# A change to a kernel

A Trainium2 kernel in raw Bass for eight cores. Each change is traced through the code before it is run; then its result is given, and at the end why.

## The inputs

The reference program's inputs, by name, type and shape, before any split over the cores:

~~~text
x: float32 [4, 256, 128]
ctx_768: float32 [4, 256, 96]
L0_xattn_ln1_g: float32 [128]
L0_xattn_ln1_b: float32 [128]
L0_xattn_ln2_g: float32 [128]
L0_xattn_ln2_b: float32 [128]
L0_xattn_ln3_g: float32 [128]
L0_xattn_ln3_b: float32 [128]
L0_xattn_sa_wq: float32 [128, 1024]
L0_xattn_sa_wk: float32 [128, 1024]
L0_xattn_sa_wv: float32 [128, 1024]
L0_xattn_sa_wo: float32 [1024, 128]
L0_xattn_sa_bo: float32 [128]
L0_xattn_ca_wq: float32 [128, 1024]
L0_xattn_ca_wk: float32 [96, 1024]
L0_xattn_ca_wv: float32 [96, 1024]
L0_xattn_ca_wo: float32 [1024, 128]
L0_xattn_ca_bo: float32 [128]
L0_xattn_ff_w1: float32 [128, 1024]
L0_xattn_ff_b1: float32 [1024]
L0_xattn_ff_w2: float32 [512, 128]
L0_xattn_ff_b2: float32 [128]
L1_xattn_ln1_g: float32 [128]
L1_xattn_ln1_b: float32 [128]
L1_xattn_ln2_g: float32 [128]
L1_xattn_ln2_b: float32 [128]
L1_xattn_ln3_g: float32 [128]
L1_xattn_ln3_b: float32 [128]
L1_xattn_sa_wq: float32 [128, 128]
L1_xattn_sa_bq: float32 [128]
L1_xattn_sa_wk: float32 [128, 128]
L1_xattn_sa_bk: float32 [128]
L1_xattn_sa_wv: float32 [128, 128]
L1_xattn_sa_bv: float32 [128]
L1_xattn_sa_wo: float32 [128, 128]
L1_xattn_sa_bo: float32 [128]
L1_xattn_ca_wq: float32 [128, 128]
L1_xattn_ca_bq: float32 [128]
L1_xattn_ca_wk: float32 [128, 96]
L1_xattn_ca_bk: float32 [128]
L1_xattn_ca_wv: float32 [128, 96]
L1_xattn_ca_bv: float32 [128]
L1_xattn_ca_wo: float32 [128, 128]
L1_xattn_ca_bo: float32 [128]
L1_xattn_mlp_w1: float32 [512, 128]
L1_xattn_mlp_b1: float32 [512]
L1_xattn_mlp_w2: float32 [128, 512]
L1_xattn_mlp_b2: float32 [128]
~~~

## The kernel

This version passes the check below. Parts that the changes do not touch are left out, as marked.

~~~python
from contextlib import ExitStack
import numpy as np
import concourse.bass as bass
from concourse import mybir
F32 = mybir.dt.float32
F32R = mybir.dt.float32r
ACT = mybir.ActivationFunctionType
ALU = mybir.AluOpType
AX = mybir.AxisListType
CORES = 8
P = 128
BATCHES, S, D, DC = 4, 256, 128, 96
OWN = S * BATCHES // CORES
HEADS = 16
HD0 = 64
SLOT = 32
DF = 512
TT = S // P
EPS = 1e-5
SCALE0, SCALE1 = 64 ** -0.5, 8 ** -0.5
UNITS = [(0, 0, 0), (0, 0, 1), (0, 1, 0), (0, 1, 1), (1, 0, 0), (1, 1, 0)]
BLOCKS = 8
LAST_GATE, LAST_UP = ("gate", 0, TT - 1), ("up", 0, TT - 1)
LN_G, LN_B = 0, 6
FF_B1 = 12
MLP_B1 = 20
MASK = 24
N_COLS = 26
ORDER = {
    "pe": """
        warm00 warm00 warm00 warm00 warm00 warm00 warm00 warm00 ln00 ctx10 warm00 ln01 v12 q00 k00 q01 S00 k01 S01 q02 v00 S02
        k02 S03 v01 T00 v02 q03 S04 k03 S05 k12 T01 T02 S06 v03 S07 T03 T04 k10 S10 PV00 T05 k11 S11 k13 PV01 S12 T06 S13 T07
        PV02 o00 S14 S15 T10 PV03 o01 S16 T11 T12 o02 o03 T13 PV10 v13 PV11 T14 ln10 v10 S17 q20 q21 T15 T16 o10 o11 PV12 S20
        T17 S21 o12 PV13 S22 S23 T20 o13 T21 v11 S24 S25 T22 PV20 ln11 S26 T23 S27 T24 q30 q31 PV21 T25 S30 S31 o20 PV22 S32 S33
        T26 T27 o21 o22 T30 S34 S35 T31 PV23 S36 T32 S37 T33 PV30 T34 T35 o23 PV31 T36 T37 PV32 o30 o31 PV33 ln20 o32 vbias00
        o33 gate00 up00 down00 ln21 warm00 gate01 up01 warm00 warm00 warm00 ln30 down01 k41 k40 q41 ln31 q40 k42 k43 S40 v41 v40
        S41 k50 S42 T40 S43 T41 k51 S44 v50 S45 T42 PV40 T43 S46 R40 vbias01 S47 T44 T45 R41 PV41 R42 T46 T47 PV42 R43 o40 PV43
        o41 o42 o43 warm00 warm00 warm00 warm00 ln40 q50 q51 S50 warm00 warm00 warm00 warm00 S51 S52 T50 S53 T51 R50 S54 T52
        PV50 S55 T53 R51 S56 T54 o50 PV51 S57 T55 o51 T56 R52 warm00 warm00 T57 PV52 warm00 R53 PV53 o52 o53 warm00 warm00
        warm00 warm00 warm00 ln50 up10 warm00 up11 warm00 down10
    """,
    "act": """
        wsplit00 ctx10 wsplit01 v12 wsplit02 q00 k00 q01 wsplit03 k01 S00 q02 S01 v00 k02 S02 v01 S03 v02 q03 k03 S04 k12 S05
        T01 v03 S06 T03 k10 S07 S10 T05 PV00 k11 k13 S11 PV01 S12 T07 S13 PV02 S14 PV03 T11 T13 PV10 v13 S15 S16 PV11 v10 S17
        q21 T15 q20 PV12 T17 S20 S21 PV13 S22 S23 v11 T21 S24 S25 PV20 S26 T23 q30 q31 S27 PV21 T25 S30 S31 PV22 S32 S33 T27 S34
        S35 PV23 T31 S36 T33 S37 PV30 T35 PV31 T37 PV32 PV33 gate00 gate01 k41 k40 q40 q41 k42 k43 v41 S40 S41 v40 k50 S42 S43
        k51 v50 S44 S45 R40 T43 S46 S47 R41 R42 T47 R43 q50 q51 S50 S51 S52 R50 S53 S54 T53 S55 R51 S56 S57 R52 T57 R53 up10
        up11
    """,
    "dve": """
        stat00 stat01 z00 wsplit00 z01 ln00 ctx10 ln01 wsplit01 q00 k00 q01 S00 k01 S01 N00 q02 N01 S02 k02 S03 N02 T00 N03 q03
        S04 k03 S05 N04 k12 T02 N05 S06 S07 scale10 N06 k10 S10 N07 N10 T04 scale11 S11 k11 k13 N11 S12 S13 N12 N13 T06 S14 S15
        N14 T10 T12 add00 S16 stat10 z10 N15 T14 ln10 N16 S17 N17 T16 q20 S20 S21 N20 N21 S22 q21 S23 N22 T20 add10 stat11 S24
        z11 N23 S25 T22 N24 S26 ln11 S27 T24 N25 N26 q30 q31 N27 S30 S31 S32 N30 N31 S33 T26 N32 T30 S34 N33 S35 N34 S36 N35 T32
        S37 N36 N37 T34 T36 add20 stat20 z20 ln20 vbias00 add30 stat21 z21 up00 ln21 down00 stat30 z30 up01 ln30 down01 stat31
        k41 z31 k40 ln31 q41 q40 k42 k43 S40 S41 R40 S42 T40 S43 k50 T41 R41 S44 S45 k51 T42 S46 R42 PV40 vbias01 S47 T44 T45
        R43 PV41 T46 PV42 PV43 add40 stat40 z40 ln40 q50 q51 S50 S51 S52 R50 T50 S53 T51 S54 R51 T52 S55 PV50 S56 T54 R52 PV51
        S57 T55 T56 R53 PV52 PV53 add50 stat50 z50 ln50 down10
    """,
# ... lines 60 to 65 left out
def orders():
    return {engine: [(word[:-2], int(word[-2]), int(word[-1])) for word in words.split()] for engine, words in ORDER.items()}
def splitter(j):
    return "dve" if j < 2 else "pool"
def copier(g):
    if g >= 4 * BLOCKS:
        return "act" if g % 4 == 3 else "dve"
    return "act" if g % 2 else "dve"
def normer(g):
    return "dve" if g >= 4 * BLOCKS - 2 else "pool"
def signals_of(task):
    kind, u, i = task
# ... lines 78 to 86 left out
        engine = copier(BLOCKS * u + i)
        return [("t_ready", "pe", 1), ("t_copied_" + engine, engine, 1)]
    if kind == "N":
        engine = normer(BLOCKS * u + i)
        return [("rd_ready", "dve", 1), ("normed_" + engine, engine, 1)]
    if kind in ("q", "k"):
        return [("side_ready", "pe", 1)] + ([("qk_hi", "act", 1), ("qk_lo", "dve", 1)] if u < 4 else [("qk1_low", "act", 1), ("qk1_ready", "dve", 1)])
    if kind == "S":
        return [("scores_ready", "pe", 1), ("max_done", "dve", 1), ("probs_ready", "act", 1)]
    if kind == "PV":
# ... lines 97 to 111 left out
def slots_of(task):
    kind, u, i = task
    half = i % 2
    return (2 * half, 2 * half + 1), S if (kind, u) == ("k", 5) else P
SIDE = ("ln", "ctx", "q", "k", "v", "vbias", "gate", "up", "down", "R")
def is_side(task):
    return task[0] in SIDE and task != LAST_GATE and not (task[0] == "q" and task[1] >= 4)
def release_of(task):
    kind, u, _ = task
    if kind in ("q", "k"):
        return "qk_lo" if u < 4 else "qk1_ready"
    if kind == "up":
        return "act0_ready" if u == 0 else "act1_ready"
    return {"ln": "h32_ready", "ctx": "c_hi_ready", "v": "v_ready", "vbias": "bias_ready", "gate": "gelu", "down": "x_ready", "R": "r_ready"}[kind]
class Counts:
    def __init__(self, order):
        self.at, self.total, self.bank, self.before = {}, {}, {}, {}
        for engine, tasks in order.items():
# ... lines 130 to 135 left out
        for n, task in enumerate(sides):
            self.bank[task] = n % 2
            self.before[task] = sides[n - 2] if n >= 2 else None
        for kind in ("PV", "o"):
# ... lines 140 to 142 left out
def block_task(kind, g):
    u, b = divmod(g, BLOCKS)
    return (kind, u, b // 2 if kind in ("PV", "R") else b)
def two_before(u, i):
    n = 4 * (u - 4) + i - 2
    return None if n < 0 else (4 + n // 4, n % 4)
def heads_of(u, b):
    return (4 * (b // 2) + b % 2, 4 * (b // 2) + 2 + b % 2) if u < 4 else (2 * b, 2 * b + 1)
def build(nc, x_in, ctx_in, wqk_sa, wq_ca, wk_ca, wv0_sa, wv0_ca, wo0, w1_0, w2_0,
          wqk1_sa, wq1_ca, wk1_ca, wv1_sa, wv1_ca, wo1, w1_1, w2_1, cols_in, qk_bias_in, rows_in, vcols_in, ident_in, out):
    order = orders()
    counts = Counts(order)
    with ExitStack() as ctx:
        def sb(name, shape, dt=F32):
            return ctx.enter_context(nc.sbuf_tensor(name, shape, dt))
# ... lines 158 to 164 left out
        wqk1_sas = sb("wqk1_sa_s", [P, 2, 512])
        wq1_cas, wk1_cas = sb("wq1_ca_s", [P, 512]), sb("wk1_ca_s", [DC, 512])
# ... lines 167 to 170 left out
        cols = sb("cols", [P, N_COLS])
        rows = sb("rows", [P, 6, D])
        vcols = sb("vcols", [P, 2, 4, P])
        ident = sb("ident", [P, P])
        half_neg = sb("half_neg", [P, TT])
        qk_bias = sb("qk_bias", [P, 2 * P + 2 * S])
        ones, unread = sb("ones", [P, P]), sb("unread", [P, 1])
        X = sb("x_res", [P, TT, D])
        stats, mv = sb("stats", [P, TT, 6]), sb("mv", [P, TT, 2])
# ... lines 180 to 184 left out
        C = sb("ctx_tokens", [P, TT, DC])
        c32 = sb("c32", [DC, S])
        c_hi, c_lo = sb("c_hi", [DC, S], F32R), sb("c_lo", [DC, S], F32R)
        q_hi, q_lo, k_hi, k_lo = ([sb(f"{x}_{part}{c}", [P, 8, S], F32R) for c in range(2)] for x in "qk" for part in ("hi", "lo"))
        V0 = [sb(f"v0_{c}", [P, TT, 1024]) for c in range(2)]
        q1 = q_lo[0][:, 4:6, :].rearrange("p a b -> p (a b)").rearrange("p (c q) -> p c q", c=4)
        k1 = [q_lo[0][:, 0:4, :], k_lo[0][:, 0:4, :]]
# ... lines 192 to 198 left out
        neg_max = sb("neg_max", [P, 4, 2])
        den, rd = sb("den", [P, 4, 2]), sb("rd", [P, 4, 2])
        rd_wide, r_rows = sb("rd_wide", [P, 2, 4, SLOT]), sb("r_rows", [P, 2, P])
        gate = sb("gate", [P, 4, P])
        hidden = sb("hidden", [P, 4, P])
        banks = [ctx.enter_context(nc.psum_tensor(f"bank{i}", [P, 512], F32)) for i in range(8)]
        score_bank = banks[0:2]
        t_bank = banks[2:4]
# ... lines 207 to 209 left out
        sem = lambda name: ctx.enter_context(nc.semaphore(name))
        side_ready, scores_ready, t_ready, pv_done, o_part = (
            sem("side_ready"), sem("scores_ready"), sem("t_ready"), sem("pv_done"), sem("o_part"))
# ... lines 213 to 217 left out
        q_scaled = sem("q_scaled")
        qk_hi, qk_lo, qk1_low, qk1_ready, v_ready = sem("qk_hi"), sem("qk_lo"), sem("qk1_low"), sem("qk1_ready"), sem("v_ready")
# ... lines 220 to 224 left out
        gelu, act0_ready, act1_ready = sem("gelu"), sem("act0_ready"), sem("act1_ready")
# ... lines 226 to 228 left out
            qk1_low, qk1_ready, v_ready, max_done, probs_ready, rd_ready, normed_pool, normed_dve, t_copied_act, t_copied_dve,
            o_copied, x_ready, bias_ready, gelu, act0_ready, act1_ready, q_scaled, rd_spread, r_ready, o_scaled)}
        assert set(counts.total) == set(sems)
        consts_set, ones_set, qk_bias_loaded = sem("consts_set"), sem("ones_set"), sem("qk_bias_loaded")
        x_loaded, consts_loaded, rows_loaded, ctx_loaded = sem("x_loaded"), sem("consts_loaded"), sem("rows_loaded"), sem("ctx_loaded")
        wqk_loaded = [sem(f"wqk_sa{j}_loaded") for j in range(4)]
        wk_ca_loaded, wk_ca_hi_loaded, wq_ca_loaded = sem("wk_ca_loaded"), sem("wk_ca_hi_loaded"), sem("wq_ca_loaded")
# ... lines 236 to 247 left out
        def full(t):
            return t[tuple(slice(None) for _ in t.shape)]
        def nth(signal, *task):
            return counts.at[signal.name, task]
        def x_update(n, tt):
            return ("down", 0, tt) if n == 3 else ("add", UNITS.index({1: (0, 0, tt), 2: (0, 1, tt), 4: (1, 0, 0), 5: (1, 1, 0)}[n]), 0)
        def h_of(n, tt):
            return (h_ff if n % 3 == 2 else h32)[:, tt * P:(tt + 1) * P]
        def t_copied(g):
            return sems["t_copied_" + copier(g)]
        def out_of_pv(u):
            return o_copied if u < 4 else o_scaled
        def bank_of(task):
            return side_bank[counts.bank[task]] if is_side(task) else t_bank[task[2]]
        def lows_of(task):
            w = len(slots_of(task)[0]) * slots_of(task)[1]
            return qk1_lows[:, counts.bank[task], 0:w] if is_side(task) else o_un[:, 4 + 2 * task[2]:6 + 2 * task[2], :].rearrange("p a b -> p (a b)")
        def w_lo_ready(j):
            return sems["w_lo_" + splitter(j)]
        def len_of(task):
            return 4 if task[1] >= 2 else 2
        def part_of(task, low):
            kind, u, i = task
            n = len_of(task)
            cross = int(u in (1, 2, 3))
            dst = ((q_hi, q_lo) if kind == "q" else (k_hi, k_lo))[low][cross]
            tokens = slice(0, S) if u < 2 else slice(UNITS[u][2] * P, (UNITS[u][2] + 1) * P)
            return dst[:, n * i:n * (i + 1), tokens]
        with nc.Block() as block:
            @block.sync
            def _(sp):
                sp.dma_start(X[:, :, :], x_in.rearrange("(t p) d -> p t d", p=P)).then_inc(x_loaded, 16)
                sp.dma_start(full(ident), ident_in).then_inc(consts_loaded, 16)
                sp.dma_start(C[:, :, :], ctx_in.rearrange("(t p) d -> p t d", p=P)).then_inc(ctx_loaded, 16)
                sp.dma_start(full(wv0[1]), wv0_ca).then_inc(w_loaded["wv0c"], 16)
                for j in range(1, 4):
                    sp.dma_start(wqk_f[:, j, :, :], wqk_sa[:, j, :, :]).then_inc(wqk_loaded[j], 16)
                sp.dma_start(full(wv0[0]), wv0_sa).then_inc(w_loaded["wv0"], 16)
                sp.dma_start(full(rows), rows_in).then_inc(rows_loaded, 16)
                sp.dma_start(wk_ca_f, wk_ca).then_inc(wk_ca_loaded, 16)
                sp.dma_start(full(wq_ca_s), wq_ca).then_inc(wq_ca_loaded, 16)
                for n in range(4):
                    sp.dma_start(qk_bias[SLOT * n:SLOT * n + 2, :], qk_bias_in[n, :, :]).then_inc(qk_bias_loaded, 16)
                for k in ("wo0", "kv1c", "vb", "ff0", "qkv1", "ff1"):
                    for dst, src in weights[k]:
                        sp.dma_start(full(dst), src).then_inc(w_loaded[k], 16)
                sp.wait_ge(x_ready, nth(x_ready, "down", 1, 0))
                sp.dma_start(out, X[:, 0, :]).then_inc(stored, 16)
                sp.wait_ge(stored, 16)
            @block.gpsimd
            def _(pool):
                nc.gpsimd.memset(half_neg[:, :], -0.5).then_inc(consts_set, 1)
                nc.gpsimd.memset(V1[0][:, :, :, :], 0.0).then_inc(consts_set, 1)
                pool.wait_ge(consts_set, 2)
                for task in order["pool"]:
                    kind, u, i = task
                    if kind == "stat":
                        pool.wait_ge(var_eps, nth(var_eps, *task))
                        nc.gpsimd.tensor_tensor(rstd[:, i:i + 1], ve[:, i:i + 1], half_neg[:, 0:1], ALU.pow).then_inc(rstd_ready, 1)
                        if (u, i) == (0, TT - 1):
                            pool.dma_start(full(wk_ca_hi), wk_ca).then_inc(wk_ca_hi_loaded, 16)
                    elif kind == "z":
                        pool.wait_ge(z_ready, nth(z_ready, *task))
                        if u == 0:
                            pool.wait_ge(rows_loaded, 16)
                        if u in (3, 4):
                            pool.wait_ge(bias_ready, nth(bias_ready, "vbias", 0, u - 3))
                        nc.gpsimd.tensor_tensor(X[:, i, :], X[:, i, :], rows[:, u, :], ALU.add).then_inc(x_bias, 1)
                    elif kind == "wsplit" and u == 0:
                        pool.wait_ge(w_hi_ready, nth(w_hi_ready, *task))
                        nc.gpsimd.tensor_tensor(wqk_lo[:, i, :, :], wqk_f[:, i, :, :], wqk_hi[:, i, :, :].bitcast(F32), ALU.subtract).then_inc(w_lo_pool, 1)
                    elif kind == "wsplit" and u == 1:
                        pool.wait_ge(wk_ca_loaded, 16)
                        pool.wait_ge(wk_ca_hi_loaded, 16)
                        cs = slice(i * 512, (i + 1) * 512)
                        nc.gpsimd.tensor_tensor(wk_ca_lo[:, cs], wk_ca_f[:, cs], wk_ca_hi[:, cs].bitcast(F32), ALU.subtract).then_inc(ca_lo_ready, 1)
                        if i == 1:
                            pool.wait_ge(ca_lo_ready, nth(ca_lo_ready, *task))
                            nc.gpsimd.memset(V1[1][:, :, :, :], 0.0).then_inc(consts_set, 1)
                    elif kind == "N":
                        g = BLOCKS * u + i
                        pool.wait_ge(rd_ready, nth(rd_ready, *task))
                        nc.gpsimd.tensor_tensor(probs[:, g % 4, :, :], probs[:, g % 4, :, :], rd[:, g % 4, :].unsqueeze(2).to_broadcast([P, 2, S]),
                                                ALU.mult).then_inc(normed_pool, 1)
                    elif kind == "R":
                        slot = (BLOCKS * u + 2 * i) % 4
                        pool.wait_ge(rd_ready, nth(rd_ready, *task))
                        if two_before(u, i):
                            pool.wait_ge(side_ready, nth(side_ready, "R", *two_before(u, i)))
                        nc.gpsimd.tensor_copy(rd_wide[:, i % 2, :, :], rd[:, slot:slot + 2, :].rearrange("p a b -> p (a b)").unsqueeze(2)
                                              .to_broadcast([P, 4, SLOT])).then_inc(rd_spread, 1)
            @block.tensor
            def _(pe):
                mm = nc.tensor.matmul
                def side(task):
                    before = counts.before[task]
                    if before is not None:
                        freed = sems[release_of(before)]
                        pe.wait_ge(freed, nth(freed, *before))
                    return side_bank[counts.bank[task]]
                def split_product(o, w_h, w_l, a_h, a_l):
                    mm(o, w_h, a_h, start=True, stop=False)
                    mm(o, w_h, a_l, start=False, stop=False)
                    return mm(o, w_l, a_h, start=False, stop=True)
                blocks_scored = 0
                for task in order["pe"]:
# ... lines 354 to 398 left out
                    elif kind in ("q", "k"):
                        b = side(task) if is_side(task) else bank_of(task)
                        n, tt, which = 3 + UNITS[u][1], i // 2, "qk".index(kind)
                        cs, w = slots_of(task)
                        row = SLOT * (2 * UNITS[u][1] + which)
                        if kind == "q":
                            pe.wait_ge(q_scaled, nth(q_scaled, "scale", 1, u - 4))
                            if (u, i) == (4, LAST_GATE[2]):
                                pe.wait_ge(gelu, nth(gelu, *LAST_GATE))
                            g = BLOCKS * u - 2 + i
                            pe.wait_ge(t_copied(g), nth(t_copied(g), *block_task("T", g)))
                        pe.wait_ge(qk_bias_loaded, 64)
                        half = cs[0] // 2
                        mm(b[:, 0:2 * w], qk_bias[row:row + 2, half * P:(half + 1) * P], qk_bias[row:row + 2, 2 * P + S - w:2 * P + S + w],
                           start=True, stop=False, tile_position=(row, 0))
                        if (kind, u) == ("k", 5):
                            pe.wait_ge(w_loaded["kv1c"], 16 * len(weights["kv1c"]))
                            pe.wait_ge(c32_ready, nth(c32_ready, "ctx", 1, 0))
                            weight, tokens = wk1_cas, c32[:, :]
                        else:
                            pe.wait_ge(w_loaded["qkv1"], 16 * len(weights["qkv1"]))
                            pe.wait_ge(h32_ready, nth(h32_ready, "ln", n, tt))
                            weight, tokens = wq1_cas if u == 5 else wqk1_sas[:, which, :], h_of(n, tt)
                        for j, c in enumerate(cs):
                            last = mm(b[:, j * w:(j + 1) * w], weight[:, c * P:(c + 1) * P], tokens, start=False, stop=(j == 1))
                        last.then_inc(side_ready, 1)
                    elif kind == "v" and u < 2:
                        b = side(task)
# ... lines 427 to 558 left out
                    elif kind == "down":
                        b = side(task)
                        w = (w2_0s, w2_1s)[u]
                        act_ready = (act0_ready, act1_ready)[u]
                        for k in range(4):
                            pe.wait_ge(act_ready, nth(act_ready, "up", 0, i) - 3 + k if u == 0 else nth(act_ready, "up", 1, k // 2) - 1 + k % 2)
                            last = mm(b[:, 0:D], hidden[:, k, :], w[:, k, :], start=(k == 0), stop=(k == 3))
                        last.then_inc(side_ready, 1)
            @block.scalar
            def _(act):
                act.dma_start(wqk_f[:, 0, :, :], wqk_sa[:, 0, :, :]).then_inc(wqk_loaded[0], 16)
                act.dma_start(full(cols), cols_in).then_inc(consts_loaded, 16)
                fn = nc.scalar.activation
                for task in order["act"]:
# ... lines 573 to 578 left out
                    elif kind == "ctx":
                        act.wait_ge(side_ready, nth(side_ready, *task))
                        fn(c32[:, :], b[0:DC, 0:S], ACT.Copy).then_inc(c32_ready, 1)
                        fn(c_hi[:, :], b[0:DC, 0:S], ACT.Copy).then_inc(c_hi_ready, 1)
                    elif kind in ("q", "k") and u < 4:
                        act.wait_ge(side_ready, nth(side_ready, *task))
                        fn(part_of(task, 0), b[:, :].rearrange("p (a c) -> p a c", a=len_of(task)), ACT.Copy, scale=SCALE0 if kind == "q" else 1.0)\
                            .then_inc(qk_hi, 1)
                    elif kind in ("q", "k"):
                        act.wait_ge(side_ready, nth(side_ready, *task))
                        which = "qk".index(kind)
                        if (kind, u) == ("q", 4):
                            act.wait_ge(o_part, nth(o_part, "o", 3, 3))
                        lows = lows_of(task)
                        fn(lows.bitcast(F32R), b[:, 0:lows.shape[1]], ACT.Copy, scale=cols[:, MASK + which:MASK + which + 1]).then_inc(qk1_low, 1)
                    elif kind == "v":
                        act.wait_ge(side_ready, nth(side_ready, *task))
                        if u < 2:
                            tt, half = i % 2, i // 2
                            fn(V0[u][:, tt, half * 512:(half + 1) * 512], b[:, :], ACT.Copy).then_inc(v_ready, 1)
                        else:
                            act.wait_ge(consts_set, 3)
                            tts = slice(i, i + 1) if u == 4 else slice(0, TT)
                            n = tts.stop - tts.start
                            fn(V1[u - 4][:, tts, :, 0:8], b[:, 0:n * P].rearrange("p (t h d) -> p t h d", t=n, d=8), ACT.Copy).then_inc(v_ready, 1)
                    elif kind == "S":
                        g = BLOCKS * u + i
# ... lines 606 to 622 left out
                    elif kind == "PV":
                        act.wait_ge(pv_done, nth(pv_done, *task))
                        if u >= 1:
                            act.wait_ge(o_part, nth(o_part, "o", u - 1, i))
                        fn(o_un[:, 2 * i:2 * i + 2, :].rearrange("p a b -> p (a b)"), pv_bank[:, 0:2 * P], ACT.Copy).then_inc(o_copied, 1)
                    elif kind == "R":
                        act.wait_ge(side_ready, nth(side_ready, *task))
                        if two_before(u, i):
                            act.wait_ge(o_scaled, nth(o_scaled, "PV", *two_before(u, i)))
                        fn(r_rows[:, i % 2, :], b[:, 0:P], ACT.Copy).then_inc(r_ready, 1)
                    elif kind == "gate":
                        act.wait_ge(side_ready, nth(side_ready, *task))
                        if i == 1:
                            act.wait_ge(act0_ready, nth(act0_ready, "up", 0, 0))
                        for c in range(4):
                            k = FF_B1 + 4 + c
                            fn(gate[:, c, :], b[:, c * P:(c + 1) * P], ACT.Gelu, bias=cols[:, k:k + 1]).then_inc(gelu, 1)
                        if i == 1:
                            act.wait_ge(ones_set, 1)
                            fn(unread[:, :], ones[:, 0:1], ACT.Exp)
                    elif kind == "up":
                        act.wait_ge(side_ready, nth(side_ready, *task))
                        for j in range(2):
                            c = 2 * i + j
                            fn(hidden[:, c, :], b[:, j * P:(j + 1) * P], ACT.Gelu, bias=cols[:, MLP_B1 + c:MLP_B1 + c + 1]).then_inc(act1_ready, 1)
            @block.vector
            def _(dve):
                tt_op = nc.vector.tensor_tensor
                nc.vector.memset(ones[:, :], 1.0).then_inc(ones_set, 1)
                for task in order["dve"]:
                    kind, u, i = task
# ... lines 654 to 671 left out
                    elif kind == "ln":
# ... lines 673 to 678 left out
                        if u == 0:
# ... lines 680 to 682 left out
                            dve.wait_ge(h_hi_ready, nth(h_hi_ready, *task))
                            tt_op(lo, h, hi.bitcast(F32), ALU.subtract).then_inc(h_lo_ready, 1)
                    elif kind == "ctx":
                        dve.wait_ge(c_hi_ready, nth(c_hi_ready, *task))
                        tt_op(c_lo[:, :], c32[:, :], c_hi[:, :].bitcast(F32), ALU.subtract).then_inc(c_lo_ready, 1)
                    elif kind in ("q", "k") and u < 4:
                        dve.wait_ge(qk_hi, nth(qk_hi, *task))
                        nc.vector.scalar_tensor_tensor(part_of(task, 1), b[:, :].rearrange("p (a c) -> p a c", a=len_of(task)),
                                                       SCALE0 if kind == "q" else 1.0, part_of(task, 0).bitcast(F32), ALU.mult, ALU.subtract)\
                            .then_inc(qk_lo, 1)
                    elif kind in ("q", "k"):
                        dve.wait_ge(qk1_low, nth(qk1_low, *task))
                        cs, w = slots_of(task)
                        first = i // 2 * P if u == 4 else 0
                        dst = q1[:, cs[0]:cs[1] + 1, :] if kind == "q" else k1[u - 4][:, cs[0]:cs[1] + 1, first:first + w]
                        per_tile = lambda x: x.rearrange("p (c q) -> p c q", c=len(cs))
                        tt_op(dst, per_tile(b[:, 0:len(cs) * w]), per_tile(lows_of(task)), ALU.subtract).then_inc(qk1_ready, 1)
                    elif kind == "S":
                        g = BLOCKS * u + i
                        dve.wait_ge(scores_ready, nth(scores_ready, *task))
                        scores = score_bank[g % 2][:, :].rearrange("p (a b) -> p a b", a=2)
                        nc.vector.tensor_reduce(neg_max[:, g % 4, :], scores, AX.X, ALU.max, negate=True).then_inc(max_done, 1)
                    elif kind == "N":
                        g = BLOCKS * u + i
                        dve.wait_ge(probs_ready, nth(probs_ready, "S", u, i))
                        nc.vector.reciprocal(rd[:, g % 4, :], den[:, g % 4, :]).then_inc(rd_ready, 1)
                        if normer(g) == "dve":
                            dve.wait_ge(rd_ready, nth(rd_ready, *task))
# ... lines 711 to 738 left out
                    elif kind == "down":
                        dve.wait_ge(x_bias, nth(x_bias, "z", 3 * u + 2, i))
                        dve.wait_ge(side_ready, nth(side_ready, *task))
                        tt_op(X[:, i, :], b[:, 0:D], X[:, i, :], ALU.add).then_inc(x_ready, 1)
                    elif kind == "vbias":
                        dve.wait_ge(side_ready, nth(side_ready, *task))
                        dve.wait_ge(rows_loaded, 16)
                        tt_op(rows[:, 3 + i, :], b[:, 0:D], rows[:, 3 + i, :], ALU.add).then_inc(bias_ready, 1)
                    elif kind == "scale":
                        dve.wait_ge(w_loaded["qkv1"], 16 * len(weights["qkv1"]))
                        dve.wait_ge(qk_bias_loaded, 64)
                        row = 2 * SLOT * i
                        for x in ((wqk1_sas[:, 0, :], wq1_cas[:, :])[i], qk_bias[row:row + 2, 0:2 * P]):
                            nc.vector.tensor_scalar(x, x, SCALE1, None, ALU.mult).then_inc(q_scaled, 1)
                    elif kind == "up":
                        for c in range(4):
                            dve.wait_ge(side_ready, nth(side_ready, *task) - (task == LAST_UP and c < 2))
                            dve.wait_ge(gelu, nth(gelu, "gate", 0, i) - 3 + c)
                            k = FF_B1 + c
                            o = pv_bank[:, (c - 2) * P:(c - 1) * P] if task == LAST_UP and c >= 2 else b[:, c * P:(c + 1) * P]
                            nc.vector.scalar_tensor_tensor(hidden[:, c, :], o, cols[:, k:k + 1], gate[:, c, :],
                                                           ALU.add, ALU.mult).then_inc(act0_ready, 1)
def arrange(i):
    f = lambda name: np.asarray(i[name])
    a = {}
    q, k = (f(f"L0_xattn_sa_w{c}").reshape(D, 4, 256) for c in "qk")
    a["wqk_sa"] = np.stack([q, k], 2)
    a["wq_ca"], a["wk_ca"] = f("L0_xattn_ca_wq"), f("L0_xattn_ca_wk")
    a["wv0_sa"], a["wv0_ca"] = f("L0_xattn_sa_wv"), f("L0_xattn_ca_wv")
    a["wo0"] = np.stack([f(f"L0_xattn_{k}_wo").reshape(8, P, D) for k in ("sa", "ca")]).transpose(2, 0, 1, 3)
    a["w1_0"] = f("L0_xattn_ff_w1")
    a["w2_0"] = f("L0_xattn_ff_w2").reshape(4, P, D).transpose(1, 0, 2)
    order = [4 * r + c for c in range(4) for r in range(4)]
    in_slots = (np.arange(4) < 3)[None, :, None, None]
    slots = lambda w: np.where(in_slots, w.reshape(HEADS, 1, 8, -1)[order], np.zeros(1, w.dtype)).reshape(512, -1)
    pad = lambda w: np.concatenate([w.reshape(HEADS, 8, -1), np.zeros((HEADS, SLOT - 8, w.shape[-1] if w.ndim > 1 else 1), w.dtype)], 1).reshape(512, -1)
    q, k = [f(f"L1_xattn_sa_w{c}") for c in "qk"]
    a["wqk1_sa"] = np.stack([slots(q).T, slots(k).T], 1)
    a["wq1_ca"], a["wk1_ca"] = slots(f("L1_xattn_ca_wq")).T, slots(f("L1_xattn_ca_wk")).T
    a["wv1_sa"], a["wv1_ca"] = f("L1_xattn_sa_wv").T, f("L1_xattn_ca_wv").T
    a["wo1"] = np.stack([pad(f(f"L1_xattn_{c}_wo").T).reshape(4, P, D) for c in ("sa", "ca")]).transpose(2, 0, 1, 3)
    a["w1_1"] = f("L1_xattn_mlp_w1").T
    a["w2_1"] = f("L1_xattn_mlp_w2").T.reshape(4, P, D).transpose(1, 0, 2)
    cols = np.zeros((P, N_COLS), np.float32)
    for layer in range(2):
        for n in range(3):
            cols[:, LN_G + layer * 3 + n] = f(f"L{layer}_xattn_ln{n + 1}_g")
            cols[:, LN_B + layer * 3 + n] = f(f"L{layer}_xattn_ln{n + 1}_b")
    cols[:, FF_B1:FF_B1 + 8] = f("L0_xattn_ff_b1").reshape(8, P).T
    cols[:, MLP_B1:MLP_B1 + 4] = f("L1_xattn_mlp_b1").reshape(4, P).T
    for wi, copy in enumerate((2, 1)):
        cols[np.repeat(np.arange(16) % 4 == copy, 8), MASK + wi] = 1
    a["cols"] = cols
    biases = np.stack([slots(f(f"L1_xattn_{c}_b{w}")).reshape(2, 2, P).transpose(1, 0, 2).reshape(2, 2 * P) for c in ("sa", "ca") for w in "qk"])
    a["qk_bias"] = np.concatenate([biases, np.broadcast_to(np.repeat(np.eye(2, dtype=biases.dtype), S, axis=1), (4, 2, 2 * S))], 2)
    row_names = [f"L0_xattn_{n}" for n in ("sa_bo", "ca_bo", "ff_b2")] + [f"L1_xattn_{n}" for n in ("sa_bo", "ca_bo", "mlp_b2")]
    a["rows"] = np.broadcast_to(np.stack([f(n) for n in row_names]), (P, 6, D))
    vb = np.stack([pad(f(f"L1_xattn_{c}_bv"))[:, 0].reshape(4, P) for c in ("sa", "ca")])
    a["vcols"] = np.broadcast_to(vb.transpose(2, 0, 1)[:, :, :, None], (P, 2, 4, P))
    a["ident"] = np.eye(P, dtype=np.float32)
    return a
def kernel(**inputs):
# ... lines 801 to 806 left out
    for core in range(CORES):
        s, half = divmod(core, halves)
# ... lines 809 to 811 left out
    args = [nc.dram_tensor(k, v.shape, mybir.dt.from_np(v.dtype), kind="ExternalInput").ap() for k, v in maps[0].items()]
    out = nc.dram_tensor("out", (OWN, D), F32, kind="ExternalOutput").ap()
# ... lines 814 to 817 left out
~~~

## The check

Each version is built for the chip and then run in the instruction-level simulator with its race detector on. The run must end, and the outputs must be finite and agree with the reference within bounds. A version can fail by a data race, a semaphore race, a deadlock, NaN or inf, wrong values, a read of memory that it has not written, or a refusal by the build. The simulator fills memory that was never written with NaN and refuses most reads of bytes that still belong to an earlier tile.

## Change 1, to the kernel above

~~~diff
--- before.py
+++ after.py
@@ -25,7 +25,8 @@
 FF_B1 = 12
 MLP_B1 = 20
 MASK = 24
-N_COLS = 26
+QK_BIAS = 26
+N_COLS = 58
 ORDER = {
     "pe": """
         warm00 warm00 warm00 warm00 warm00 warm00 warm00 warm00 ln00 ctx10 warm00 ln01 v12 q00 k00 q01 S00 k01 S01 q02 v00 S02
@@ -33,8 +34,8 @@
         PV02 o00 S14 S15 T10 PV03 o01 S16 T11 T12 o02 o03 T13 PV10 v13 PV11 T14 ln10 v10 S17 q20 q21 T15 T16 o10 o11 PV12 S20
         T17 S21 o12 PV13 S22 S23 T20 o13 T21 v11 S24 S25 T22 PV20 ln11 S26 T23 S27 T24 q30 q31 PV21 T25 S30 S31 o20 PV22 S32 S33
         T26 T27 o21 o22 T30 S34 S35 T31 PV23 S36 T32 S37 T33 PV30 T34 T35 o23 PV31 T36 T37 PV32 o30 o31 PV33 ln20 o32 vbias00
-        o33 gate00 up00 down00 ln21 warm00 gate01 up01 warm00 warm00 warm00 ln30 down01 k41 k40 q41 ln31 q40 k42 k43 S40 v41 v40
-        S41 k50 S42 T40 S43 T41 k51 S44 v50 S45 T42 PV40 T43 S46 R40 vbias01 S47 T44 T45 R41 PV41 R42 T46 T47 PV42 R43 o40 PV43
+        o33 gate00 up00 ln21 gate01 up01 down00 k50 down01 k51 ln30 v50 k41 k40 vbias01 ln31 q41 q40 k42 k43 S40 v41 v40
+        S41 S42 T40 S43 T41 S44 S45 T42 PV40 T43 S46 R40 S47 T44 T45 R41 PV41 R42 T46 T47 PV42 R43 o40 PV43
         o41 o42 o43 warm00 warm00 warm00 warm00 ln40 q50 q51 S50 warm00 warm00 warm00 warm00 S51 S52 T50 S53 T51 R50 S54 T52
         PV50 S55 T53 R51 S56 T54 o50 PV51 S57 T55 o51 T56 R52 warm00 warm00 T57 PV52 warm00 R53 PV53 o52 o53 warm00 warm00
         warm00 warm00 warm00 ln50 up10 warm00 up11 warm00 down10
@@ -43,8 +44,8 @@
         wsplit00 ctx10 wsplit01 v12 wsplit02 q00 k00 q01 wsplit03 k01 S00 q02 S01 v00 k02 S02 v01 S03 v02 q03 k03 S04 k12 S05
         T01 v03 S06 T03 k10 S07 S10 T05 PV00 k11 k13 S11 PV01 S12 T07 S13 PV02 S14 PV03 T11 T13 PV10 v13 S15 S16 PV11 v10 S17
         q21 T15 q20 PV12 T17 S20 S21 PV13 S22 S23 v11 T21 S24 S25 PV20 S26 T23 q30 q31 S27 PV21 T25 S30 S31 PV22 S32 S33 T27 S34
-        S35 PV23 T31 S36 T33 S37 PV30 T35 PV31 T37 PV32 PV33 gate00 gate01 k41 k40 q40 q41 k42 k43 v41 S40 S41 v40 k50 S42 S43
-        k51 v50 S44 S45 R40 T43 S46 S47 R41 R42 T47 R43 q50 q51 S50 S51 S52 R50 S53 S54 T53 S55 R51 S56 S57 R52 T57 R53 up10
+        S35 PV23 T31 S36 T33 S37 PV30 T35 PV31 T37 PV32 PV33 gate00 gate01 k50 k51 v50 k41 k40 q41 q40 k42 k43 v41 S40 S41 v40 S42 S43
+        S44 S45 R40 T43 S46 S47 R41 R42 T47 R43 q50 q51 S50 S51 S52 R50 S53 S54 T53 S55 R51 S56 S57 R52 T57 R53 up10
         up11
     """,
     "dve": """
@@ -52,8 +53,8 @@
         S04 k03 S05 N04 k12 T02 N05 S06 S07 scale10 N06 k10 S10 N07 N10 T04 scale11 S11 k11 k13 N11 S12 S13 N12 N13 T06 S14 S15
         N14 T10 T12 add00 S16 stat10 z10 N15 T14 ln10 N16 S17 N17 T16 q20 S20 S21 N20 N21 S22 q21 S23 N22 T20 add10 stat11 S24
         z11 N23 S25 T22 N24 S26 ln11 S27 T24 N25 N26 q30 q31 N27 S30 S31 S32 N30 N31 S33 T26 N32 T30 S34 N33 S35 N34 S36 N35 T32
-        S37 N36 N37 T34 T36 add20 stat20 z20 ln20 vbias00 add30 stat21 z21 up00 ln21 down00 stat30 z30 up01 ln30 down01 stat31
-        k41 z31 k40 ln31 q41 q40 k42 k43 S40 S41 R40 S42 T40 S43 k50 T41 R41 S44 S45 k51 T42 S46 R42 PV40 vbias01 S47 T44 T45
+        S37 N36 N37 T34 T36 add20 stat20 z20 ln20 vbias00 add30 stat21 z21 ln21 up00 up01 down00 stat30 z30 k50 down01 stat31 ln30 z31 k51
+        k41 k40 vbias01 ln31 q41 q40 k42 k43 S40 S41 R40 S42 T40 S43 T41 R41 S44 S45 T42 S46 R42 PV40 S47 T44 T45
         R43 PV41 T46 PV42 PV43 add40 stat40 z40 ln40 q50 q51 S50 S51 S52 R50 T50 S53 T51 S54 R51 T52 S55 PV50 S56 T54 R52 PV51
         S57 T55 T56 R53 PV52 PV53 add50 stat50 z50 ln50 down10
     """,
@@ -90,7 +91,7 @@
         engine = normer(BLOCKS * u + i)
         return [("rd_ready", "dve", 1), ("normed_" + engine, engine, 1)]
     if kind in ("q", "k"):
-        return [("side_ready", "pe", 1)] + ([("qk_hi", "act", 1), ("qk_lo", "dve", 1)] if u < 4 else [("qk1_low", "act", 1), ("qk1_ready", "dve", 1)])
+        return [("side_ready", "pe", 1)] + ([("qk_hi", "act", 1), ("qk_lo", "dve", 1)] if u < 4 else [("qk1_low", "act", 2), ("qk1_ready", "dve", 1)])
     if kind == "S":
         return [("scores_ready", "pe", 1), ("max_done", "dve", 1), ("probs_ready", "act", 1)]
     if kind == "PV":
@@ -149,7 +150,7 @@
 def heads_of(u, b):
     return (4 * (b // 2) + b % 2, 4 * (b // 2) + 2 + b % 2) if u < 4 else (2 * b, 2 * b + 1)
 def build(nc, x_in, ctx_in, wqk_sa, wq_ca, wk_ca, wv0_sa, wv0_ca, wo0, w1_0, w2_0,
-          wqk1_sa, wq1_ca, wk1_ca, wv1_sa, wv1_ca, wo1, w1_1, w2_1, cols_in, qk_bias_in, rows_in, vcols_in, ident_in, out):
+          wqk1_sa, wq1_ca, wk1_ca, wv1_sa, wv1_ca, wo1, w1_1, w2_1, cols_in, rows_in, vcols_in, ident_in, out):
     order = orders()
     counts = Counts(order)
     with ExitStack() as ctx:
@@ -173,7 +174,6 @@
         vcols = sb("vcols", [P, 2, 4, P])
         ident = sb("ident", [P, P])
         half_neg = sb("half_neg", [P, TT])
-        qk_bias = sb("qk_bias", [P, 2 * P + 2 * S])
         ones, unread = sb("ones", [P, P]), sb("unread", [P, 1])
         X = sb("x_res", [P, TT, D])
         stats, mv = sb("stats", [P, TT, 6]), sb("mv", [P, TT, 2])
@@ -199,8 +199,8 @@
         neg_max = sb("neg_max", [P, 4, 2])
         den, rd = sb("den", [P, 4, 2]), sb("rd", [P, 4, 2])
         rd_wide, r_rows = sb("rd_wide", [P, 2, 4, SLOT]), sb("r_rows", [P, 2, P])
-        gate = sb("gate", [P, 4, P])
-        hidden = sb("hidden", [P, 4, P])
+        gate = sb("gate", [P, TT, 4, P])
+        hidden = sb("hidden", [P, TT, 4, P])
         banks = [ctx.enter_context(nc.psum_tensor(f"bank{i}", [P, 512], F32)) for i in range(8)]
         score_bank = banks[0:2]
         t_bank = banks[2:4]
@@ -229,7 +229,7 @@
             qk1_low, qk1_ready, v_ready, max_done, probs_ready, rd_ready, normed_pool, normed_dve, t_copied_act, t_copied_dve,
             o_copied, x_ready, bias_ready, gelu, act0_ready, act1_ready, q_scaled, rd_spread, r_ready, o_scaled)}
         assert set(counts.total) == set(sems)
-        consts_set, ones_set, qk_bias_loaded = sem("consts_set"), sem("ones_set"), sem("qk_bias_loaded")
+        consts_set, ones_set = sem("consts_set"), sem("ones_set")
         x_loaded, consts_loaded, rows_loaded, ctx_loaded = sem("x_loaded"), sem("consts_loaded"), sem("rows_loaded"), sem("ctx_loaded")
         wqk_loaded = [sem(f"wqk_sa{j}_loaded") for j in range(4)]
         wk_ca_loaded, wk_ca_hi_loaded, wq_ca_loaded = sem("wk_ca_loaded"), sem("wk_ca_hi_loaded"), sem("wq_ca_loaded")
@@ -262,6 +262,10 @@
         def lows_of(task):
             w = len(slots_of(task)[0]) * slots_of(task)[1]
             return qk1_lows[:, counts.bank[task], 0:w] if is_side(task) else o_un[:, 4 + 2 * task[2]:6 + 2 * task[2], :].rearrange("p a b -> p (a b)")
+        def bias_of(task, c, masked):
+            kind, u, _ = task
+            k = QK_BIAS + 16 * UNITS[u][1] + 8 * "qk".index(kind) + 4 * masked + c
+            return cols[:, k:k + 1]
         def w_lo_ready(j):
             return sems["w_lo_" + splitter(j)]
         def len_of(task):
@@ -286,8 +290,6 @@
                 sp.dma_start(full(rows), rows_in).then_inc(rows_loaded, 16)
                 sp.dma_start(wk_ca_f, wk_ca).then_inc(wk_ca_loaded, 16)
                 sp.dma_start(full(wq_ca_s), wq_ca).then_inc(wq_ca_loaded, 16)
-                for n in range(4):
-                    sp.dma_start(qk_bias[SLOT * n:SLOT * n + 2, :], qk_bias_in[n, :, :]).then_inc(qk_bias_loaded, 16)
                 for k in ("wo0", "kv1c", "vb", "ff0", "qkv1", "ff1"):
                     for dst, src in weights[k]:
                         sp.dma_start(full(dst), src).then_inc(w_loaded[k], 16)
@@ -400,17 +402,12 @@
                         b = side(task) if is_side(task) else bank_of(task)
                         n, tt, which = 3 + UNITS[u][1], i // 2, "qk".index(kind)
                         cs, w = slots_of(task)
-                        row = SLOT * (2 * UNITS[u][1] + which)
                         if kind == "q":
                             pe.wait_ge(q_scaled, nth(q_scaled, "scale", 1, u - 4))
                             if (u, i) == (4, LAST_GATE[2]):
                                 pe.wait_ge(gelu, nth(gelu, *LAST_GATE))
                             g = BLOCKS * u - 2 + i
                             pe.wait_ge(t_copied(g), nth(t_copied(g), *block_task("T", g)))
-                        pe.wait_ge(qk_bias_loaded, 64)
-                        half = cs[0] // 2
-                        mm(b[:, 0:2 * w], qk_bias[row:row + 2, half * P:(half + 1) * P], qk_bias[row:row + 2, 2 * P + S - w:2 * P + S + w],
-                           start=True, stop=False, tile_position=(row, 0))
                         if (kind, u) == ("k", 5):
                             pe.wait_ge(w_loaded["kv1c"], 16 * len(weights["kv1c"]))
                             pe.wait_ge(c32_ready, nth(c32_ready, "ctx", 1, 0))
@@ -420,7 +417,7 @@
                             pe.wait_ge(h32_ready, nth(h32_ready, "ln", n, tt))
                             weight, tokens = wq1_cas if u == 5 else wqk1_sas[:, which, :], h_of(n, tt)
                         for j, c in enumerate(cs):
-                            last = mm(b[:, j * w:(j + 1) * w], weight[:, c * P:(c + 1) * P], tokens, start=False, stop=(j == 1))
+                            last = mm(b[:, j * w:(j + 1) * w], weight[:, c * P:(c + 1) * P], tokens, start=True, stop=True)
                         last.then_inc(side_ready, 1)
                     elif kind == "v" and u < 2:
                         b = side(task)
@@ -562,7 +559,7 @@
                         act_ready = (act0_ready, act1_ready)[u]
                         for k in range(4):
                             pe.wait_ge(act_ready, nth(act_ready, "up", 0, i) - 3 + k if u == 0 else nth(act_ready, "up", 1, k // 2) - 1 + k % 2)
-                            last = mm(b[:, 0:D], hidden[:, k, :], w[:, k, :], start=(k == 0), stop=(k == 3))
+                            last = mm(b[:, 0:D], hidden[:, i, k, :], w[:, k, :], start=(k == 0), stop=(k == 3))
                         last.then_inc(side_ready, 1)
             @block.scalar
             def _(act):
@@ -589,8 +586,13 @@
                         which = "qk".index(kind)
                         if (kind, u) == ("q", 4):
                             act.wait_ge(o_part, nth(o_part, "o", 3, 3))
-                        lows = lows_of(task)
-                        fn(lows.bitcast(F32R), b[:, 0:lows.shape[1]], ACT.Copy, scale=cols[:, MASK + which:MASK + which + 1]).then_inc(qk1_low, 1)
+                        act.wait_ge(consts_loaded, 32)
+                        if kind == "q":
+                            act.wait_ge(q_scaled, nth(q_scaled, "scale", 1, u - 4))
+                        lows, (cs, w) = lows_of(task).bitcast(F32R), slots_of(task)
+                        for j, c in enumerate(cs):
+                            fn(lows[:, j * w:(j + 1) * w], b[:, j * w:(j + 1) * w], ACT.Identity, scale=cols[:, MASK + which:MASK + which + 1],
+                               bias=bias_of(task, c, 1)).then_inc(qk1_low, 1)
                     elif kind == "v":
                         act.wait_ge(side_ready, nth(side_ready, *task))
                         if u < 2:
@@ -632,11 +634,9 @@
                         fn(r_rows[:, i % 2, :], b[:, 0:P], ACT.Copy).then_inc(r_ready, 1)
                     elif kind == "gate":
                         act.wait_ge(side_ready, nth(side_ready, *task))
-                        if i == 1:
-                            act.wait_ge(act0_ready, nth(act0_ready, "up", 0, 0))
                         for c in range(4):
                             k = FF_B1 + 4 + c
-                            fn(gate[:, c, :], b[:, c * P:(c + 1) * P], ACT.Gelu, bias=cols[:, k:k + 1]).then_inc(gelu, 1)
+                            fn(gate[:, i, c, :], b[:, c * P:(c + 1) * P], ACT.Gelu, bias=cols[:, k:k + 1]).then_inc(gelu, 1)
                         if i == 1:
                             act.wait_ge(ones_set, 1)
                             fn(unread[:, :], ones[:, 0:1], ACT.Exp)
@@ -644,7 +644,7 @@
                         act.wait_ge(side_ready, nth(side_ready, *task))
                         for j in range(2):
                             c = 2 * i + j
-                            fn(hidden[:, c, :], b[:, j * P:(j + 1) * P], ACT.Gelu, bias=cols[:, MLP_B1 + c:MLP_B1 + c + 1]).then_inc(act1_ready, 1)
+                            fn(hidden[:, 0, c, :], b[:, j * P:(j + 1) * P], ACT.Gelu, bias=cols[:, MLP_B1 + c:MLP_B1 + c + 1]).then_inc(act1_ready, 1)
             @block.vector
             def _(dve):
                 tt_op = nc.vector.tensor_tensor
@@ -691,12 +691,14 @@
                                                        SCALE0 if kind == "q" else 1.0, part_of(task, 0).bitcast(F32), ALU.mult, ALU.subtract)\
                             .then_inc(qk_lo, 1)
                     elif kind in ("q", "k"):
-                        dve.wait_ge(qk1_low, nth(qk1_low, *task))
                         cs, w = slots_of(task)
                         first = i // 2 * P if u == 4 else 0
-                        dst = q1[:, cs[0]:cs[1] + 1, :] if kind == "q" else k1[u - 4][:, cs[0]:cs[1] + 1, first:first + w]
-                        per_tile = lambda x: x.rearrange("p (c q) -> p c q", c=len(cs))
-                        tt_op(dst, per_tile(b[:, 0:len(cs) * w]), per_tile(lows_of(task)), ALU.subtract).then_inc(qk1_ready, 1)
+                        dve.wait_ge(qk1_low, nth(qk1_low, *task))
+                        for j, c in enumerate(cs):
+                            dst = q1[:, c, :] if kind == "q" else k1[u - 4][:, c, first:first + w]
+                            last = nc.vector.scalar_tensor_tensor(dst, b[:, j * w:(j + 1) * w], bias_of(task, c, 0),
+                                                                  lows_of(task)[:, j * w:(j + 1) * w], ALU.add, ALU.subtract)
+                        last.then_inc(qk1_ready, 1)
                     elif kind == "S":
                         g = BLOCKS * u + i
                         dve.wait_ge(scores_ready, nth(scores_ready, *task))
@@ -746,9 +748,9 @@
                         tt_op(rows[:, 3 + i, :], b[:, 0:D], rows[:, 3 + i, :], ALU.add).then_inc(bias_ready, 1)
                     elif kind == "scale":
                         dve.wait_ge(w_loaded["qkv1"], 16 * len(weights["qkv1"]))
-                        dve.wait_ge(qk_bias_loaded, 64)
-                        row = 2 * SLOT * i
-                        for x in ((wqk1_sas[:, 0, :], wq1_cas[:, :])[i], qk_bias[row:row + 2, 0:2 * P]):
+                        dve.wait_ge(consts_loaded, 32)
+                        k = QK_BIAS + 16 * i
+                        for x in ((wqk1_sas[:, 0, :], wq1_cas[:, :])[i], cols[:, k:k + 8]):
                             nc.vector.tensor_scalar(x, x, SCALE1, None, ALU.mult).then_inc(q_scaled, 1)
                     elif kind == "up":
                         for c in range(4):
@@ -756,7 +758,7 @@
                             dve.wait_ge(gelu, nth(gelu, "gate", 0, i) - 3 + c)
                             k = FF_B1 + c
                             o = pv_bank[:, (c - 2) * P:(c - 1) * P] if task == LAST_UP and c >= 2 else b[:, c * P:(c + 1) * P]
-                            nc.vector.scalar_tensor_tensor(hidden[:, c, :], o, cols[:, k:k + 1], gate[:, c, :],
+                            nc.vector.scalar_tensor_tensor(hidden[:, i, c, :], o, cols[:, k:k + 1], gate[:, i, c, :],
                                                            ALU.add, ALU.mult).then_inc(act0_ready, 1)
 def arrange(i):
     f = lambda name: np.asarray(i[name])
@@ -788,9 +790,12 @@
     cols[:, MLP_B1:MLP_B1 + 4] = f("L1_xattn_mlp_b1").reshape(4, P).T
     for wi, copy in enumerate((2, 1)):
         cols[np.repeat(np.arange(16) % 4 == copy, 8), MASK + wi] = 1
+    for n, (c, w) in enumerate((c, w) for c in ("sa", "ca") for w in "qk"):
+        bias = slots(f(f"L1_xattn_{c}_b{w}")).reshape(4, P).T
+        k = QK_BIAS + 8 * n
+        cols[:, k:k + 4] = bias
+        cols[:, k + 4:k + 8] = np.where(cols[:, MASK + n % 2:MASK + n % 2 + 1] == 1, bias, np.zeros_like(bias))
     a["cols"] = cols
-    biases = np.stack([slots(f(f"L1_xattn_{c}_b{w}")).reshape(2, 2, P).transpose(1, 0, 2).reshape(2, 2 * P) for c in ("sa", "ca") for w in "qk"])
-    a["qk_bias"] = np.concatenate([biases, np.broadcast_to(np.repeat(np.eye(2, dtype=biases.dtype), S, axis=1), (4, 2, 2 * S))], 2)
     row_names = [f"L0_xattn_{n}" for n in ("sa_bo", "ca_bo", "ff_b2")] + [f"L1_xattn_{n}" for n in ("sa_bo", "ca_bo", "mlp_b2")]
     a["rows"] = np.broadcast_to(np.stack([f(n) for n in row_names]), (P, 6, D))
     vb = np.stack([pad(f(f"L1_xattn_{c}_bv"))[:, 0].reshape(4, P) for c in ("sa", "ca")])
~~~

### Trace

1. The hunks, in order.
- `N_COLS` goes 26 to 58, with `QK_BIAS = 26`.
- PE order: `ln21 gate01 up01` move ahead of `down00`; `k50 k51 v50 vbias01` move early; `q41` stays before `q40`; some `warm00` go.
- ACT and DVE orders follow.
- `signals_of`: `qk1_low` becomes 2 per layer-1 task.
- The `qk_bias` argument, tile, semaphore and four DMAs go.
- `gate` and `hidden` gain a `TT` dimension.
- `bias_of` is new.
- PE q/k drops the bias matmul; both products use `start=True, stop=True`.
- PE `down` reads `hidden[:, i, k, :]`.
- ACT q/k: two `Identity` calls with scale and bias from `cols`.
- ACT `gate` loses its `act0_ready` wait; `up` writes `hidden[:, 0, c, :]`.
- DVE q/k: two `scalar_tensor_tensor`, only the last incrementing.
- `scale` multiplies `cols[:, k:k + 8]`.
- `arrange` fills the 32 new columns.

2. Columns. `bias_of` gives 26 + 16·UNITS[u][1] + 8·which + 4·masked + c. `arrange` enumerates (sa,q), (sa,k), (ca,q), (ca,k) as n = 0..3 with k = 26 + 8n. Unit 4 q is 26..33, unit 4 k 34..41, unit 5 q 42..49, unit 5 k 50..57. The last index is 57, inside 58. `slots(...)` of a 128-vector gives 512x1, and `reshape(4, P).T` makes column c tile c, matching `weight[:, c * P:(c + 1) * P]`. The mask is `MASK + n % 2`, 0 for q and 1 for k, as in `MASK + which`. These agree.

3. Arithmetic. ACT gives lows = round(mask·b + masked bias). Where mask is 1 this is the rounded full value; elsewhere it is 0, since the masked bias is 0. DVE gives (b + bias) − lows: the residue where mask is 1, the full value elsewhere. The fourth copy has zero weights and zero bias. This equals the old result up to rounding.

4. Scaling. `scale` i = 0 multiplies columns 26..33 and i = 1 columns 42..49: exactly the q biases, plain and masked. It still makes two increments, as before. ACT q waits `q_scaled` at `nth(q_scaled, "scale", 1, u - 4)`. DVE reads the scaled columns after waiting `qk1_low`, which ACT raises only after that wait. The k columns are never rewritten. Both `cols` and `ident` raise `consts_loaded`, so 32 means both landed; ACT and DVE both wait 32. Closed.

5. PSUM without the bias matmul. For k50, w = 256: j = 0 writes b[:, 0:256] and j = 1 writes b[:, 256:512], one bank. The second `start=True` clears written bits over the whole bank. Does that hurt j = 0? The Trainium skill's PSUM page says the bits are cleared and not the data, and nothing accumulates on either half afterwards. For w = 128, the columns are 0:128 and 128:256, and only 256 are read. Closed.

6. Shapes and legality. `q1[:, c, :]` is [128, 128]; `k1[1][:, c, 0:256]` is [128, 256], against slices of w = 256. For k42, half is 0 and first is 128, so c = 0, 1 write tokens 128:256. The DVE operation takes one PSUM tensor, one SBUF tensor and an SBUF [P, 1] scalar, all starting at partition 0. ACT takes scale and bias as [P, 1] columns, which its page permits. Legal.

7. The counts of `qk1_low`. ACT makes two calls per task, both incrementing, and `signals_of` says 2, so `nth` is the task's last value. Thus DVE starts on the bank only when ACT is done with it. On DVE, one increment follows two operations. Can `qk1_ready` rise while the j = 0 output is still open? The Trainium skill describes the Vector queue as strict FIFO, with the next operation starting after the pipe empties and updates firing on completion; its warning is about a dependent read by the next operation with no wait. Here j = 1 reads nothing that j = 0 wrote, and consumers wait on the semaphore after j = 1. Closed for order of completion, though it is the thinnest point in the change.

8. New side sequence. Give ln20 bank a: vbias00 b, gate00 a, up00 b, ln21 a, up01 b, down00 a, k50 b, down01 a, k51 b, ln30 a, v50 b, k41 a, k40 b, vbias01 a, ln31 b, k42 a, k43 b, v41 a, v40 b, R40 a. `gate01` is in `t_bank[1]`, and q40/q41 in `t_bank[0]`/`t_bank[1]`.
- ln21 waits gelu of gate00; up01 waits act0_ready of up00; down00 waits h32_ready of ln21.
- k50 waits up01; down01 waits down00; k51 waits qk1_ready of k50; ln30 waits down01; v50 waits k51; k41 waits ln30; k40 waits v_ready of v50; vbias01 waits k41; ln31 waits k40.

9. Does DVE's order close a cycle with these? DVE runs `z21 ln21 up00 up01 down00 stat30 z30 k50 down01 stat31 ln30 z31 k51 k41 k40 vbias01 ln31 q41 q40`. PE reaches ln21 after up00, needing vbias00, gate00 and, by `z_ready`, z21, which DVE runs before ln21, so DVE ln21 clears. up00 and up01 then need gelu, and ACT does gate00 and gate01 back to back. PE down00 needs up00; DVE down00 follows. DVE k50 needs ACT k50, next on ACT after gate01. PE k51 needs only DVE k50, so ln30 issues and DVE ln30 clears before k51. PE v50 then needs DVE k51, and ACT v50 follows k51. ACT takes `k41 k40 q41 q40`, as PE does. No cycle. The Pool order is left out, but stat30, z30, stat31, z31 keep their relative order on DVE, and z30/z31 need only vbias00.

10. Later part. PE v41 waits k42 and v40 waits k43, both earlier on ACT and DVE. R40 waits v41; R41 waits v40, and ACT has `v40` before `S42`. DVE keeps its old sequence of S, T, R and PV there. No new dependence.

11. `gate` and `hidden`. ACT gate01 writes `gate[:, 1, ...]` while DVE reads `gate[:, 0, ...]`, so the removed wait guarded nothing that remains. DVE up01 writes `hidden[:, 1, ...]` before down00 has read `hidden[:, 0, ...]`; these are disjoint. Unit 1 `up` writes `hidden[:, 0, c]`, and its `side_ready` follows down00 on PE. `down10` has i = 0, matching. up01's upper half in `pv_bank` keeps its two `side_ready` steps.

12. Early k50/k51/v50. k50 and k51 write `k_lo[0][:, 0:4, :]`, last read by the self-attention scores of units 0 and 1, ending with S13 on PE long before k50. c32 is guarded by `c32_ready` for k; weights by `kv1c`. ACT v50 waits `consts_set` 3, the third memset being V1[1]. `qk1_lows` is reused per bank: k50 and k51 share bank b, and k51 waits qk1_ready of k50; k41 in bank a is followed by vbias01, which waits k41. The declaration of `qk1_lows`, with any alias, is left out.

13. vbias01 early. It updates `rows[:, 4, :]`, read by Pool z40 behind `bias_ready`. The q lows in `o_un` keep their wait on `o_part`. Space grows by 4096 − 3072 + 128 = 1152 bytes per partition; the total cannot be formed.

14. Weighing. No certain fault was found. The riskiest new access is DVE's j = 0 write into `k1`/`q1`, signalled only by `last.then_inc(qk1_ready, 1)`, which in-order completion closes; next is the early k50, closed by `freed` waits in `side` and `c32_ready`. What remains is in omitted lines. The forecast is a pass.

Verdict before the run: it passes the check (chance of passing: 82 in 100).

### Result

The version passed the check. It also gave the right result on a Trainium2 chip.

## Why change 1 passed

A near version failed with a data race:

~~~text
PsumBankConflict: PSUM bank conflict (core 0): DVE READ(bank6) and the earlier Activation READ(bank6) both use PSUM bank 6, partitions 0-31, and nothing orders them: the earlier instruction is Activation instruction #139 and engine DVE is only synchronized with Activation instructions through #138.
Prior Instruction I-2013 : ACT Activation out=[dt.float32r@qk1_lows_set+256:[[1024, 128], [1, 256]]] in=[dt.float32@bank6_set+256:[[512, 128], [1, 256]], dt.float32@cols_set+55:[[58, 128], [1, 1]], dt.float32@cols_set+25:[[58, 128], [1, 1]], 0] func=ActivationFunctionType.Identity  update:S[qk1_low]++1
[cut]
~~~

From that version to this one:

~~~diff
--- before.py
+++ after.py
@@ -694,7 +694,7 @@
                         cs, w = slots_of(task)
                         first = i // 2 * P if u == 4 else 0
+                        dve.wait_ge(qk1_low, nth(qk1_low, *task))
                         for j, c in enumerate(cs):
                             dst = q1[:, c, :] if kind == "q" else k1[u - 4][:, c, first:first + w]
-                            dve.wait_ge(qk1_low, nth(qk1_low, *task) - 1 + j)
                             last = nc.vector.scalar_tensor_tensor(dst, b[:, j * w:(j + 1) * w], bias_of(task, c, 0),
                                                                   lows_of(task)[:, j * w:(j + 1) * w], ALU.add, ALU.subtract)
~~~

The rule is in the PSUM page of the Trainium skill, and the message applies it to two reads: two engines may not use one bank and quadrant at once, reads included, whatever the columns.

The change splits ACT's read of the task's bank into two `Identity` calls and DVE's read into two `scalar_tensor_tensor` calls. `signals_of` now gives `("qk1_low", "act", 2)`. In the passing version `dve.wait_ge(qk1_low, nth(qk1_low, *task))` stands before the loop. For `k50`, the first layer-1 task on ACT, that value is 2, so both ACT reads are finished before DVE touches the bank.

The near version waited `nth(qk1_low, *task) - 1 + j`: 1 for j = 0 and 2 for j = 1. Value 1 covers only the first ACT call. The low half's data is ready, but ACT may still be reading columns 256 to 511 of the same bank.

The message fits. ACT #139 writes `qk1_lows_set+256` from `bank6_set+256` with bias column 55 = 26 + 16 + 8 + 4 + 1, that is unit 5 k, masked, c = 1, hence `k50`, j = 1. DVE is synchronized only through #138. The DVE instruction is not printed; it is likely the j = 0 call of `k50`.

The trace in hindsight. The forecast was right. Step 7 decided it: two increments, and DVE "starts on the bank only when ACT is done with it". Step 14 nevertheless ranked the j = 0 write behind one increment as riskiest, not this bank read.

Step 7's "the next operation starting after the pipe empties" is false as a general fact: the VectorE page adds that an operation not held starts earlier. Its FIFO argument remains. Step 9's "z30/z31 need only vbias00" is false: Pool also waits `z_ready`. Step 10's "No new dependence" is too strong: by the bank alternation `R40` used to wait for `k51` and `R41` for `R40`, and now they wait for `v41` and `v40`, as the step itself lists. Both are earlier on ACT, so its conclusion stands.

The 1152 bytes, column indices and bank alternation recount correctly. Step 9's Pool order, step 12's `qk1_lows` declaration and step 13's space total rested on left-out lines. The pass settles that the build fits and no deadlock or checked race occurs.

To carry over. When one PSUM read is split into pieces that another engine also reads, check that the wait before the second engine's first piece covers the first engine's last access to every bank and quadrant that this piece touches, not just the piece whose data is needed.
